# A change to a kernel

A Trainium2 kernel in raw Bass. Each change is traced through the code before it is run; then its result is given, and at the end why.

## The inputs

From the reference program:

~~~python
kernel_name = 'mk_adaln_ffn_d2_seqx_r4_cb9d26'
~~~

The reference program's inputs, by name, type and shape:

~~~text
x: float32 [4, 512, 256]
cond_8: float32 [4, 8]
L0_cond_weight: float32 [8, 256, 256]
L0_cond_mask: float32 [256, 256]
L0_cond_bias: float32 [256]
L0_ffn_router_w: float32 [8, 256]
L0_ffn_expert_weights: float32 [8, 256, 256]
L1_cond_W_base: float32 [256, 256]
L1_cond_b_base: float32 [256]
L1_cond_As: float32 [8, 16, 256]
L1_cond_Bs: float32 [8, 256, 16]
L1_ffn_gate_w: float32 [256, 8]
L1_ffn_exp_gate: float32 [8, 256, 352]
L1_ffn_exp_up: float32 [8, 256, 352]
L1_ffn_exp_down: float32 [8, 352, 256]
L1_ffn_sh_gate: float32 [2, 256, 352]
L1_ffn_sh_up: float32 [2, 256, 352]
L1_ffn_sh_down: float32 [2, 352, 256]
~~~

## The kernel

This version passes the check below. Parts that the changes do not touch are left out, as marked.

~~~python
from contextlib import ExitStack
import concourse.bass as bass
from concourse import mybir
ALU = mybir.AluOpType
ACT = mybir.ActivationFunctionType
AX = mybir.AxisListType
F32 = mybir.dt.float32
F16 = mybir.dt.float16
I32 = mybir.dt.int32
P = 128
HI, LO = 0, 1
PASSES = ((HI, HI), (LO, HI), (HI, LO))
SWB = 64.0
SH0 = SWB
SX = 8.0
SW = 64.0
SWC = 32.0
SH1 = SX * SWC
SA = 512.0
# ... lines 20 to 31 stand in the diff
    TPB = S // P
    PAIRS = E // 2
    PW = 2 * D
    NEXP, WE = w1.shape[1:]
    FT = 3
    F = (WE - FT * D) // (2 * KT)
    FS = [min(P, F - P * f) for f in range(FT)]
    SHARED = NEXP - E
    FLAT = NEXP * WE
    NP = NT
    PIECE = FLAT // NP
    K_TOP = 2
    TILES = (N * K_TOP + E * (P - 1)) // P
# ... lines 45 to 47 left out
    SF = SHARED * F
    REST = SF % P
    ST = SF // P + 1
# ... lines 51 to 59 stand in the diff
    results = nc.dram_tensor("results", (P + K_TOP * N, D), F32).ap()
    with ExitStack() as ctx:
        def sb(name, shape, dt, where=ctx):
            return where.enter_context(nc.sbuf_tensor(name, shape, dt))
        def sem(name):
            return ctx.enter_context(nc.semaphore(name))
        def flat(ap):
            return ap.rearrange("p a b -> p (a b)")
        xrow = sb("xrow", [P, NT, ROW], F16)
        hs = sb("hs", [P, 2, KT, N], F16)
        x1 = sb("x1", [P, NT, D], F32)
        w1s = sb("w1s", [P, 2, FLAT], F16)
# ... lines 72 to 78 stand in the diff
        ident = sb("ident", [P, P], F32)
        ident16 = sb("ident16", [P, P], F16)
        before = sb("before", [P, P], F16)
        ones16 = sb("ones16", [P, P], F16)
        zrow = sb("zrow", [P, ROW], F16)
# ... lines 84 to 102 left out
        exp_warm = sb("exp_warm", [1, 1], F32)
        warm = sb("warm", [P, 512], F16)
        xs = xrow[:, :, 0:2 * D].rearrange("p t (a k n) -> p t a k n", a=2, k=KT)
        place = xrow[:, :, 2 * D:ROW].bitcast(I32)
# ... lines 107 to 113 stand in the diff
        second = ExitStack()
        piece = sb("piece", [P, 2, PIECE], F32, second)
        la = sb("la", [P, D], F32, second)
        lb = sb("lb", [P, D], F32, second)
        lbw = sb("lbw", [P, 2, D], F32, second)
# ... lines 119 to 125 left out
        rT = sb("rT", [P, 2, 2, KT, P], F16)
        ract = sb("ract", [P, 2, 2, F], F16)
        aT = sb("aT", [P, 2, FT, 2, P], F16)
        yb = sb("yb", [P, 2, D], F32)
# ... lines 130 to 136 stand in the diff
                .rearrange("p (k w) -> p k w", k=KT) for hl in range(2) for n in range(2)]
# ... lines 138 to 172 stand in the diff
            "s_exq",
            "s_exp",
            "s_r0",
# ... lines 176 to 215 left out
            "s_scaled",
            "s_add1",
            "s_cmb",
# ... lines 219 to 225 stand in the diff
        s_row = [sem(f"s_row{c}") for c in range(2)]
        s_ids = [sem(f"s_ids{c}") for c in range(2)]
# ... lines 228 to 233 stand in the diff
            o = k * 2 * SF + (g * full + f * P if f < ST - 1 else 2 * full)
            return w1s[:, hl, o:o + (P if f < ST - 1 else 2 * REST)]
        def w_dn(hl, f):
            o = KT * 2 * SF + f * D
            return w1s[0:SR[f], hl, o:o + D]
        def chunk(c, hl):
            return xs[:, c * TPB:(c + 1) * TPB, hl].rearrange("p t k n -> p k t n")
        def side(i):
            return (i + i // EARLY) % 2
        def h_bank(i):
            return bank[(i + 4) % 6 if i < B * KT else 4 + i % 2]
# ... lines 245 to 252 left out
        def run_tiles(eng, step, ahead):
# ... lines 254 to 257 left out
                step(j * 2 + 3, 1)
                step(j * 2 + 4, 0)
            for s in range(3 + 2 * pairs, TILES + 1):
# ... lines 261 to 282 stand in the diff
            sp.dma_start(wb_in[:], wbase).then_inc(sm["s_lw"], 16)
            for i in range(NP):
                if i >= 2:
                    sp.wait_ge(sm["s_pclo"], i - 1)
                sp.dma_start(piece[:, i % 2], w1_flat[:, i * PIECE:(i + 1) * PIECE]).then_inc(s_piece[i], 16)
                if i == 0:
                    sp.wait_ge(sm["s_const"], 1)
                if i >= 2:
                    first, end = ((i + n - 2) * TILES // (NP - 2) for n in range(2))
                    sp.dma_start(slot_rows[first * P:end * P, :].rearrange("(i p) w -> p i w", p=P),
                                 zrow[:].unsqueeze(1).to_broadcast([P, end - first, ROW])).then_inc(sm["s_zero"], 16)
            def load(i, par):
                sp.dma_start(rows[:, par], slot_rows[bass.ds(i * P, P), :]).then_inc(s_row[par], 16)
            def step(s, par):
                if known(s + 4):
                    sp.wait_ge(sm["s_ra"], s + 3)
                    load(s + 4, par)
                if known(s):
                    if again(s):
                        sp.wait_ge(s_put[par], landed(s - 2, par))
                    sp.dma_start(ids[:, par:par + 1].bitcast(F16),
                                 slot_rows[bass.ds(s * P, P), 2 * D:ROW]).then_inc(s_ids[par], 16)
            sp.wait_ge(sm["s_scat"], 16 * K_TOP * NT)
# ... lines 306 to 308 left out
            sp.wait_ge(s_put[0], 16 * ((TILES + 1) // 2))
            sp.wait_ge(s_put[1], 16 * (TILES // 2))
# ... lines 311 to 315 left out
            for t in range(0, NT, 2):
                sp.wait_ge(sm["s_acc"], t + 2)
                sp.wait_ge(sm["s_cmb"], t + 2)
                sp.dma_start(out[:, t:t + 2], x1[:, t:t + 2]).then_inc(sm["s_out"], 16)
            sp.wait_ge(sm["s_out"], 16 * TWO)
        @block.gpsimd
        def _(pool):
            done = [0]
            def link(ins):
                done[0] += 1
                ins.then_inc(sm["s_pool"], 1)
                pool.wait_ge(sm["s_pool"], done[0])
# ... lines 328 to 337 left out
            nc.gpsimd.memset(sel16[:], 0.0)
            link(nc.gpsimd.memset(ones16[:], 1.0))
            nc.gpsimd.affine_select(out=ident16[:], in_=ones16[:], compare_op=ALU.is_equal, fill=0.0, base=0,
# ... lines 341 to 356 stand in the diff
                                        w1s[:, HI, i * PIECE:(i + 1) * PIECE], ALU.subtract).then_inc(sm["s_pclo"], 1)
            pool.wait_ge(sm["s_zero"], 16 * (NP - 2))
            pool.wait_ge(sm["s_idx"], 1)
# ... lines 360 to 376 left out
            for t in range(NT):
                c, q = t // TPB, t % TPB
                if t % TPB == 0 and c != B - 1:
                    pool.wait_ge(sm["s_acc"], (c + 1) * TPB)
                pool.wait_ge(sm["s_scaled"], t + 1)
                nc.gpsimd.tensor_tensor(x1[:, t], x1[:, t], yg[c][:, 0, q], ALU.add).then_inc(sm["s_add1"], 1)
        @block.scalar
        def _(act):
            def h_hi(layer, c):
                act.wait_ge(sm["s_bsc"], 1)
                for o in range(KT):
                    i = layer * B * KT + c * KT + o
# ... lines 389 to 437 stand in the diff
                act.wait_ge(sm["s_tr"], m + 1)
                nc.scalar.activation(xs[:, 2 * m:2 * m + 2, HI], turned(), ACT.Copy, scale=SX).then_inc(sm["s_trhi"], 1)
            def copy_rows(c, tiles=(0, TPB - 1)):
                for t in range(c * TPB + tiles[0], c * TPB + tiles[1] + 1):
                    act.wait_ge(sm["s_rt"], t + 1)
                    nc.scalar.activation(xrow[:, t, 0:2 * D], bank16[4 + t % 2][:, 0:2 * D],
                                         ACT.Copy).then_inc(sm["s_rows"], 1)
            def split_piece(i):
                act.wait_ge(s_piece[i], 16)
                nc.scalar.activation(w1s[:, HI, i * PIECE:(i + 1) * PIECE], piece[:, i % 2], ACT.Copy,
                                     scale=SW).then_inc(sm["s_pchi"], 1)
                act.wait_ge(sm["s_pchi"], i + 1)
                nc.scalar.activation(piece[:, i % 2], piece[:, i % 2], ACT.Copy, scale=SW).then_inc(sm["s_pcsc"], 1)
            def wl_hi(b):
# ... lines 452 to 459 stand in the diff
                if m >= 1:
                    tr_hi(m - 1)
                if m < B:
                    wl_hi(m)
                if m == 0:
                    act.wait_ge(sm["s_comb"], 2 * E)
# ... lines 466 to 473 stand in the diff
                if m >= 3 and m % 2 == 1:
                    copy_rows((m - 3) // 2)
                split_piece(2 * m + 1)
            def shared_act(i):
                c, f, p = i // ST, i % ST, side(i)
                M = SR[f]
                gate = bank[2 * p][0:P] if f < ST - 1 else bank[2 * p][REST:2 * REST]
# ... lines 481 to 485 left out
                nc.scalar.activation(sil[0:M, p], gate, ACT.Silu, scale=1.0 / (SH1 * SW)).then_inc(sm["s_sil"], 1)
# ... lines 487 to 493 left out
                if f == 0 and c >= 2:
                    act.wait_ge(sm["s_dn"], (c - 1) * TPB)
                nc.scalar.activation(acts[0:M, c % 2, f, HI], prod[0:M, p], ACT.Copy).then_inc(sm["s_ahi"], 1)
# ... lines 497 to 503 stand in the diff
                    act.wait_ge(sm["s_rg"], i + 1)
                    if again(i):
                        act.wait_ge(sm["s_rprod"], i - 1)
                    nc.scalar.activation(sil[:, q, 0:F], bank[2 * q][:, 0:F], ACT.Silu,
                                         scale=1.0 / (SH1 * SW)).then_inc(sm["s_rsil"], 1)
# ... lines 509 to 511 left out
                    nc.scalar.activation(ract[:, q, HI], prod[:, q, 0:F], ACT.Copy).then_inc(sm["s_rhi"], 1)
                i = s - 1
                if known(i):
# ... lines 515 to 517 left out
                    nc.scalar.activation(yb[:, q], bank[6 + q][:, 0:D], ACT.Copy).then_inc(sm["s_ry"], 1)
# ... lines 519 to 521 left out
            for i in range(EARLY, B * ST):
                shared_act(i)
                for c in SCALED.get(i, ()):
                    act.wait_ge(s_yg[c], 16 * K_TOP)
                    act.wait_ge(sm["s_w1"], 1)
                    for t in range(c * TPB, (c + 1) * TPB):
                        y = yg[c][:, 0, t % TPB]
                        nc.scalar.activation(y, y, ACT.Copy, scale=W1[:, t:t + 1]).then_inc(sm["s_scaled"], 1)
        @block.vector
        def _(dve):
            done = [0]
            def link(ins):
                done[0] += 1
                ins.then_inc(sm["s_dve"], 1)
                dve.wait_ge(sm["s_dve"], done[0])
            def h_lo(layer, c):
                for o in range(KT):
                    i = layer * B * KT + c * KT + o
                    dve.wait_ge(sm["s_hhi"], i + 1)
                    nc.vector.scalar_tensor_tensor(hs[:, LO, o, c * S:(c + 1) * S], h_bank(i)[:],
# ... lines 542 to 596 stand in the diff
                return a.unsqueeze(1).to_broadcast([P, NT, E])
            def top(src, best, onehot, tiles):
                h = tiles.stop - tiles.start
                link(nc.vector.tensor_reduce(best[:, tiles], src, AX.X, ALU.max))
# ... lines 601 to 605 left out
            def largest(tiles):
                top(lg[:, tiles], M1, oh1, tiles)
                nc.vector.tensor_tensor(ex[:, tiles], lg[:, tiles], each(M1, tiles),
                                        ALU.subtract).then_inc(sm["s_exq"], 1)
            def second(tiles):
# ... lines 611 to 618 stand in the diff
                link(nc.vector.scalar_tensor_tensor(S2[:, tiles], SUM[:, tiles], EPS_TOPK, S2[:, tiles], ALU.mult,
                                                    ALU.add))
                link(nc.vector.reciprocal(REC[:, tiles], S2[:, tiles]))
                link(nc.vector.tensor_scalar(REC[:, tiles], REC[:, tiles], 1.0 / (SH0 * SW), None, ALU.mult))
                link(nc.vector.tensor_tensor(coef[:, tiles], t1[:, tiles], each(REC, tiles), ALU.mult))
                link(nc.vector.tensor_tensor(t1[:, tiles], t1[:, tiles], coef[:, tiles], ALU.mult))
                link(nc.vector.tensor_reduce(S2[:, tiles], t1[:, tiles], AX.X, ALU.add))
# ... lines 626 to 645 stand in the diff
                                               ALU.mult, ALU.subtract).then_inc(sm["s_trlo"], 1)
            def lora_scaled(b):
                if b >= 2:
                    dve.wait_ge(sm["s_lora"], b - 1)
                nc.vector.tensor_scalar(lbw[:, b % 2], lb[:], ercol[:, b:b + 1], LORA_SCALE * SWC, ALU.mult,
                                        ALU.mult).then_inc(sm["s_lbw"], 1)
            def wl_sum(b):
                dve.wait_ge(sm["s_lora"], b + 1)
                nc.vector.scalar_tensor_tensor(wl[:, b % 2], wb_in[:], SWC, bank[7][:], ALU.mult,
                                               ALU.add).then_inc(sm["s_wlf"], 1)
                if b + 1 < B:
                    lora_scaled(b + 1)
            def wl_lo(b):
                dve.wait_ge(sm["s_wlhi"], b + 1)
                nc.vector.tensor_tensor(flat(wls[:, b, LO]), wl[:, b % 2], flat(wls[:, b, HI]),
                                        ALU.subtract).then_inc(sm["s_wllo"], 1)
            dve.wait_ge(sm["s_lw"], 48)
# ... lines 663 to 669 stand in the diff
                    n = 2 * (m * PAIRS + j)
                    for h in range(2):
                        e = 2 * j + h
                        for a in range(2):
# ... lines 674 to 678 left out
                            nc.vector.scalar_tensor_tensor(x1[:, t], bank[(n + a) % 4][:, h * D:(h + 1) * D],
                                                           coef[:, t, e:e + 1], x1[:, t], ALU.mult,
# ... lines 681 to 686 stand in the diff
                        wl_sum(m)
                    if j == 2 and m >= 1:
# ... lines 689 to 703 stand in the diff
                link(nc.vector.reciprocal(REC, S2))
                link(nc.vector.tensor_scalar(REC, REC, 1.0 / (SA * SW), None, ALU.mult))
                link(nc.vector.tensor_tensor(coef[:], t1[:], each(REC, ALL), ALU.mult))
                link(nc.vector.tensor_tensor(t1[:], oh1[:], coef[:], ALU.mult))
                link(nc.vector.tensor_reduce(W1, t1[:], AX.X, ALU.add))
                link(nc.vector.tensor_tensor(t1[:], oh2[:], coef[:], ALU.mult))
                nc.vector.tensor_reduce(W2, t1[:], AX.X, ALU.add).then_inc(sm["s_w1"], 1)
# ... lines 711 to 729 left out
            def tile_experts():
# ... lines 731 to 735 left out
                for n, first_tile in enumerate((2, 3, 5, 6)):
                    tiles = te[:, first_tile:first_tile + 2 * LOOPS - 1:2]
                    ins = nc.vector.tensor_copy(te4[:, :, n], tiles)
                ins.then_inc(sm["s_idx"], 1)
            def combine(t):
                c, q = t // TPB, t % TPB
                dve.wait_ge(sm["s_add1"], t + 1)
                nc.vector.scalar_tensor_tensor(x1[:, t], yg[c][:, 1, q], W2[:, t:t + 1], x1[:, t],
                                               ALU.mult, ALU.add).then_inc(sm["s_cmb"], 1)
            def shared_dve(i):
# ... lines 746 to 752 left out
                nc.vector.scalar_tensor_tensor(prod[0:M, p], up, SA / (SH1 * SW), sil[0:M, p], ALU.mult,
                                               ALU.mult).then_inc(sm["s_prod"], 1)
# ... lines 755 to 757 left out
                nc.vector.tensor_tensor(acts[0:M, c % 2, f, LO], prod[0:M, p], acts[0:M, c % 2, f, HI],
                                        ALU.subtract).then_inc(sm["s_alo"], 1)
# ... lines 760 to 785 left out
            def step(s, par):
                i, q = s - 1, 1 - par
                if known(i):
# ... lines 789 to 794 left out
                    nc.vector.tensor_copy(aT[0:FS[n], q, n].rearrange("p a n -> p (a n)").bitcast(F32),
                                          bank[5][0:FS[n], n * P:FT * P]).then_inc(sm["s_rcx"], 1)
                i = s + 2
                if known(i):
# ... lines 799 to 801 left out
                    nc.vector.tensor_copy(rT[:, par].rearrange("p a k n -> p (a k n)").bitcast(F32),
                                          bank[4][:, 0:D]).then_inc(sm["s_rx"], 1)
                i = s + 1
                if known(i):
                    dve.wait_ge(sm["s_ru"], i + 1)
                    dve.wait_ge(sm["s_rsil"], i + 1)
                    nc.vector.scalar_tensor_tensor(prod[:, q, 0:F], bank[2 * q + 1][:, 0:F], SA / (SH1 * SW),
                                                   sil[:, q, 0:F], ALU.mult, ALU.mult).then_inc(sm["s_rprod"], 1)
                    dve.wait_ge(sm["s_rhi"], i + 1)
                    nc.vector.tensor_tensor(ract[:, q, LO], prod[:, q, 0:F], ract[:, q, HI],
                                            ALU.subtract).then_inc(sm["s_rlo"], 1)
# ... lines 813 to 829 left out
        def _(pe):
            def group(out_ap, terms, s=None):
                for i, (l, r) in enumerate(terms):
                    mm = nc.tensor.matmul(out_ap, l, r, start=(i == 0), stop=(i == len(terms) - 1))
                if s is not None:
                    mm.then_inc(sm[s], 1)
                return mm
# ... lines 837 to 859 stand in the diff
                for t in range(c * TPB, (c + 1) * TPB):
# ... lines 861 to 876 stand in the diff
                if b >= 1:
                    pe.wait_ge(sm["s_wlf"], b)
                for k in range(KT):
                    mm = nc.tensor.matmul(bank[7][:, k * D:(k + 1) * D], la[:, k * P:(k + 1) * P], lbw[:, b % 2],
                                          start=True, stop=True)
                mm.then_inc(sm["s_lora"], 1)
            def transposes(m):
# ... lines 884 to 890 stand in the diff
                    for k in range(KT):
                        o = (a * KT + k) * P
                        mm = nc.tensor.transpose(bank[6][:, o:o + P], x1[:, 2 * m + a, k * P:(k + 1) * P], ident[:])
                mm.then_inc(sm["s_tr"], 1)
            def token_rows(c, tiles):
                for t in range(c * TPB + tiles[0], c * TPB + tiles[1] + 1):
                    if t >= c * TPB + 2:
                        pe.wait_ge(sm["s_rows"], t - 1)
                    for a in range(2):
                        for k in range(KT):
                            o = (a * KT + k) * P
                            mm = nc.tensor.transpose(bank16[4 + t % 2][:, o:o + P], hs[:, a, k, t * P:(t + 1) * P],
                                                     ident16[:])
                    mm.then_inc(sm["s_rt"], 1)
            def layer1_input(c):
                pe.wait_ge(sm["s_trlo"], (c + 1) * TPB // 2)
# ... lines 907 to 913 stand in the diff
                        pe.wait_ge(sm["s_w0lo"], j + 1)
                        if j < 2:
                            pe.wait_ge(sm["s_hlo"], (j + 2) * KT)
                    for a in range(2):
# ... lines 918 to 920 left out
                        t = 2 * m + a
                        group(bank[n % 4][:], [(hs[:, x, k, t * P:(t + 1) * P], w0s[:, y, k, j * PW:(j + 1) * PW])
# ... lines 923 to 932 stand in the diff
                        c = (m - 3) // 2
                        if j == 0:
                            layer1_input(c)
                        if j == 2:
                            pe.wait_ge(sm["s_hlo"], (B + c + 1) * KT)
# ... lines 938 to 943 left out
            def down(c, parts=(range(ST),)):
                for part in parts:
                    pe.wait_ge(sm["s_alo"], c * ST + part[-1] + 1)
                    for q in range(TPB):
                        if part[0] == 0:
# ... lines 949 to 951 left out
                            else:
                                pe.wait_ge(sm["s_acc"], (c - 1) * TPB + q + 1)
                        for f in part:
                            for n, (a, b) in enumerate(PASSES):
                                mm = nc.tensor.matmul(bank[4 + q][:, 0:D],
                                                      acts[0:SR[f], c % 2, f, a, q * P:(q + 1) * P], w_dn(b, f),
                                                      start=(f == 0 and n == 0), stop=(f == ST - 1 and n == 2))
                        if part[-1] == ST - 1:
                            mm.then_inc(sm["s_dn"], 1)
            def gate_up(i, between=None):
# ... lines 962 to 968 left out
                for g in range(2 if f < ST - 1 else 1):
                    if g and between is not None:
                        transposes(between)
                    mm = group(bank[2 * p + g][0:P if f < ST - 1 else 2 * REST],
                               [(w_gu(a, k, g, f), hs[:, b, k, c * S:(c + 1) * S])
                                for k in range(KT) for a, b in PASSES])
                mm.then_inc(sm["s_gu"], 1)
            def ranks():
# ... lines 977 to 982 left out
                for t in range(NT, 2 * NT):
                    mm = nc.tensor.matmul(bank[6][:, NT * E:NT * E + E], ones16[:], sel[:, t * E:(t + 1) * E],
                                          start=(t == NT), stop=(t == 2 * NT - 1))
                mm.then_inc(sm["s_rank"], 1)
# ... lines 987 to 1006 left out
            def step(s, par, down_at, gate_at):
                q = 1 - par
                i = s + 2
                if known(i):
# ... lines 1011 to 1013 left out
                    for a in range(2):
                        for k in range(KT):
                            o = (a * KT + k) * P
                            mm = nc.tensor.transpose(bank16[4][:, o:o + P], rows[:, par, o:o + P], ident16[:])
                    mm.then_inc(sm["s_ra"], 1)
# ... lines 1019 to 1027 left out
                if known(i):
                    pe.wait_ge(sm["s_rlo"], i + 1)
                    for f in range(FT):
                        for a in range(2):
                            o = (2 * f + a) * P
                            mm = nc.tensor.transpose(bank16[5][0:FS[f], o:o + P],
                                                     ract[:, par, a, f * P:f * P + FS[f]], ident16[:])
                    mm.then_inc(sm["s_rc"], 1)
# ... lines 1036 to 1042 left out
            pe.wait_ge(sm["s_acc"], TPB + 1)
# ... lines 1044 to 1064 left out
def kernel(x, cond_8, L0_cond_weight, L0_cond_mask, L0_cond_bias, L0_ffn_router_w, L0_ffn_expert_weights,
           L1_cond_W_base, L1_cond_b_base, L1_cond_As, L1_cond_Bs, L1_ffn_gate_w, L1_ffn_exp_gate,
           L1_ffn_exp_up, L1_ffn_exp_down, L1_ffn_sh_gate, L1_ffn_sh_up, L1_ffn_sh_down):
    import numpy as np
    import concourse.bacc as bacc
    from concourse.bass_utils import run_bass_kernel_spmd
    Bb, S, D = x.shape
# ... lines 1072 to 1077 stand in the diff
        n = wg.shape[0]
        gu = np.concatenate([wg, wu], axis=2).reshape(n, KT, P, 2 * F).transpose(2, 0, 1, 3).reshape(P, n, -1)
        ft = -(-F // P)
        dn = np.zeros((n, ft * P, D), wd.dtype)
        dn[:, :F] = wd
        dn = dn.reshape(n, ft, P, D).transpose(2, 0, 1, 3).reshape(P, n, -1)
        return np.concatenate([gu, dn], axis=2)
    def side_by_side(wg, wu, wd):
# ... lines 1086 to 1090 left out
        return np.concatenate([w.reshape(-1, P, w.shape[1]).transpose(1, 0, 2).reshape(P, -1)
                               for w in (gu, dn)], axis=1)
    x = np.asarray(x)
    tok = x.reshape(N, D)
    c = np.asarray
# ... lines 1096 to 1106 stand in the diff
        "w0": by_k(c(L0_ffn_expert_weights).transpose(1, 0, 2).reshape(D, E * D)),
        "wbase": by_k(c(L1_cond_W_base).T).reshape(P, KT * D),
        "bias1": np.ascontiguousarray(c(L1_cond_b_base).reshape(KT, P).T),
        "lora_a": c(L1_cond_As).reshape(E * R, D),
# ... lines 1111 to 1118 left out
    build_program(nc, out=out, **aps)
    r = run_bass_kernel_spmd(nc, [ins], core_ids=[0])
    return r.results[0]["out"].reshape(P, N // P, D).transpose(1, 0, 2).reshape(Bb, S, D)
~~~

## The check

Each version is built for the chip and then run in the instruction-level simulator with its race detector on. The run must end, and the outputs must be finite and agree with the reference within bounds. A version can fail by a data race, a semaphore race, a deadlock, NaN or inf, wrong values, a read of memory that it has not written, or a refusal by the build. The simulator fills memory that was never written with NaN and refuses most reads of bytes that still belong to an earlier tile. The race detector takes semaphore waits and drains, with what follows from them, as order. Queue order serves between TensorE's matmuls and transposes, except in the row-tile case below; on another engine it does not order a compute instruction's write after an earlier compute instruction's read, whatever the distance. It also counts as data races, when nothing orders them, two engines on one PSUM bank and 32-partition quadrant, reads included; two matmuls from different row tiles of one tiling mode into one bank and quadrant; and two Pool instructions in which different Q7 cores both read or both write the same 16 partitions, the cores being counted from each operand's start partition. A wait on an engine's compute instruction covers its earlier compute instructions. Most reads of SBUF or PSUM bytes last written under another tensor's name are refused, padding included.

## Change 1, to the kernel above

~~~diff
--- before.py
+++ after.py
@@ -20,12 +20,13 @@
 LORA_SCALE = 2.0
 EPS_TOPK = 1e-6
 FAR = 1e30
-def build_program(nc, cond_row, cond_er, xT, x, wc, mask, bias0, router, w0, wbase, bias1, lora_a, lora_b,
+def build_program(nc, cond_gt, cond_er, xT, x, wc, mask, bias0, router, w0, wbase, bias1, lora_a, lora_b,
                   gate, w1, out):
     _, KT, N = xT.shape
     D = KT * P
     B = cond_er.shape[1]
-    G = wc.shape[1]
+    GH, TQ = wc.shape[1:3]
+    Q = P // TQ
     E = gate.shape[2]
     S = N // B
     NT = N // P
@@ -51,9 +52,8 @@
     SR = [P] * (ST - 1) + [REST]
     EARLY = 3 * ST
     DOWN = {ST + 1: 0, EARLY - 1: 1, EARLY + 1: 2}
-    WARM = 9
+    WARM = 14
     SCALED = {EARLY + 1: (0, 1), EARLY + 3: (2,), B * ST - 1: (3,)}
-    G2 = G - 2
     ROW = 2 * D + 2
     w1_flat = w1.rearrange("p e w -> p (e w)")
     slot_rows = nc.dram_tensor("slot_rows", (TILES * P, ROW), F16).ap()
@@ -72,7 +72,9 @@
         wls = sb("wls", [P, B, 2, KT, D], F16)
         rs = sb("rs", [P, 2, 2, KT, E], F16)
         rin = sb("rin", [P, 2, KT, E], F32)
-        ycol = sb("ycol", [P, B * G], F32)
+        ycol = sb("ycol", [P, GH * B], F32)
+        stack = sb("stack", [P, Q], F32)
+        mix = sb("mix", [P, GH * B, Q], F32)
         ercol = sb("ercol", [P, B], F32)
         b_in = sb("b_in", [P, 2, KT], F32)
         b_sc = sb("b_sc", [P, 2, KT], F32)
@@ -107,7 +109,6 @@
         l0 = ExitStack()
         w0s = sb("w0s", [P, 2, KT, E * D], F16, l0)
         first = ExitStack()
-        wbs = sb("wbs", [P, B, 2, KT, D], F16, first)
         mask_in = sb("mask_in", [P, KT * D], F32, first)
         wacc = sb("wacc", [P, B, KT * D], F32, first)
         first.close()
@@ -130,7 +131,7 @@
         yg0 = sb("yg0", [P, K_TOP, TPB, D], F32)
         acts = sb("acts", [P, 2, ST, 2, S], F16)
         ids = sb("ids", [P, 2], I32)
-        wc_in = x1[:].rearrange("p a b -> p (a b)").rearrange("p (g w) -> p g w", g=G)
+        wc_in = x1[:].rearrange("p a b -> p (a b)").rearrange("p (h q w) -> p h q w", h=GH, q=TQ)
         w0_in = [w1s[:, hl, FLAT - (n + 1) * 2 * KT * PW:FLAT - n * 2 * KT * PW].bitcast(F32)
                  .rearrange("p (k w) -> p k w", k=KT) for hl in range(2) for n in range(2)]
         x_in = [w1s[:, hl, FLAT - 4 * KT * PW - (n + 1) * 2 * KT * S:FLAT - 4 * KT * PW - n * 2 * KT * S].bitcast(F32)
@@ -138,35 +139,27 @@
         YW = 2 * K_TOP * TPB * D
         yg = [yg0[:]] + [w1s[:, HI, FLAT - (n + 1) * YW:FLAT - n * YW].bitcast(F32)
                          .rearrange("p (k t d) -> p k t d", k=K_TOP, t=TPB) for n in range(B - 1)]
-        diag_at = FLAT - 4 * KT * PW - 4 * KT * S - 2 * 2 * G * P
-        diag = w1s[:, HI, diag_at:diag_at + 2 * 2 * G * P].bitcast(F32).rearrange("p (b g m) -> p b g m", b=2, g=G)
         bank = [ctx.enter_context(nc.psum_tensor(f"bank{i}", [P, 512], F32)) for i in range(8)]
         bank16 = [b[:].bitcast(F16) for b in bank]
         names = (
             "s_y",
             "s_mask",
             "s_small",
-            "s_xm",
             "s_lw",
             "s_zero",
             "s_const",
             "s_pool",
             "s_dve",
             "s_warm",
-            "s_diag",
-            "s_wbp",
+            "s_mix",
+            "s_mixed",
             "s_wacc",
-            "s_wbhi",
-            "s_wblo",
-            "s_xhi",
-            "s_xlo",
             "s_rsp",
             "s_bsc",
             "s_h",
             "s_hhi",
             "s_hlo",
             "s_w0hi",
-            "s_w0sc",
             "s_w0lo",
             "s_log",
             "s_lg",
@@ -219,7 +212,8 @@
             "s_out",
         )
         sm = {n: sem(n) for n in names}
-        s_wc = [sem(f"s_wc{c}") for c in range(4)]
+        s_wc = [sem(f"s_wc{c}") for c in range(2 * GH)]
+        s_x1 = [sem(f"s_x1{c}") for c in range(2)]
         s_xin = [sem(f"s_xin{c}") for c in range(B)]
         s_w0in = [sem(f"s_w0in{c}") for c in range(PAIRS)]
         s_piece = [sem(f"s_piece{c}") for c in range(NP)]
@@ -228,6 +222,8 @@
         s_put = [sem(f"s_put{c}") for c in range(2)]
         s_yg = [sem(f"s_yg{c}") for c in range(B)]
         SMALL = 16 * 5
+        PARTS = [slice(0, TPB), slice(TPB, 2 * TPB), slice(2 * TPB, NT)]
+        ALL = slice(0, NT)
         block = ctx.enter_context(nc.Block())
         def w_gu(hl, k, g, f):
             full = SF - REST
@@ -261,22 +257,27 @@
                 step(s, s % 2)
         @block.sync
         def _(sp):
-            sp.dma_start(ycol[:], cond_row.partition_broadcast(P).rearrange("p a n -> p (a n)")).then_inc(sm["s_y"], 16)
-            for i in range(4):
-                sp.dma_start(wc_in[:, 2 * i:2 * i + 2, :], wc[:, 2 * i:2 * i + 2, :]).then_inc(s_wc[i], 16)
+            sp.dma_start(ycol[:], cond_gt).then_inc(sm["s_y"], 16)
+            half = TQ // 2
+            for i in range(2 * GH):
+                h, q = i // 2, i % 2 * half
+                sp.dma_start(wc_in[:, h, q:q + half], wc[:, h, q:q + half]).then_inc(s_wc[i], 16)
             sp.dma_start(mask_in[:], mask).then_inc(sm["s_mask"], 16)
-            sp.dma_start(b_in[:, 0], bias0).then_inc(sm["s_small"], 16)
-            sp.dma_start(b_in[:, 1], bias1).then_inc(sm["s_small"], 16)
-            sp.dma_start(rin[:, 0], router).then_inc(sm["s_small"], 16)
-            sp.dma_start(rin[:, 1], gate).then_inc(sm["s_small"], 16)
-            sp.dma_start(ercol[:], cond_er).then_inc(sm["s_small"], 16)
-            for c in range(B):
+            def load_x(c):
                 sp.dma_start(x_in[c], xT[:, :, c * S:(c + 1) * S]).then_inc(s_xin[c], 16)
-            for c in range(B):
-                sp.dma_start(w0_in[c], w0[:, :, c * PW:(c + 1) * PW]).then_inc(s_w0in[c], 16)
-            sp.wait_ge(sm["s_wacc"], 3)
-            sp.wait_ge(sm["s_wbp"], 1)
-            sp.dma_start(x1[:], x).then_inc(sm["s_xm"], 16)
+            def load_w0(j):
+                sp.dma_start(w0_in[j], w0[:, :, j * PW:(j + 1) * PW]).then_inc(s_w0in[j], 16)
+            load_x(0)
+            load_x(1)
+            load_w0(0)
+            load_x(2)
+            load_x(3)
+            load_w0(1)
+            sp.wait_ge(sm["s_mixed"], B)
+            sp.dma_start(x1[:, 0:TPB], x[:, 0:TPB]).then_inc(s_x1[0], 16)
+            load_w0(2)
+            load_w0(3)
+            sp.dma_start(x1[:, TPB:NT], x[:, TPB:NT]).then_inc(s_x1[1], 16)
             sp.wait_ge(sm["s_h"], B * KT)
             sp.dma_start(la[:], lora_a).then_inc(sm["s_lw"], 16)
             sp.dma_start(lb[:], lora_b).then_inc(sm["s_lw"], 16)
@@ -341,16 +342,6 @@
                                     pattern=[[-1, P]], channel_multiplier=1)
             nc.gpsimd.affine_select(out=before[:], in_=ones16[:], compare_op=ALU.is_gt, fill=0.0, base=0,
                                     pattern=[[1, P]], channel_multiplier=-1).then_inc(sm["s_const"], 1)
-            def x_lo(c):
-                pool.wait_ge(sm["s_xhi"], c + 1)
-                nc.gpsimd.tensor_tensor(chunk(c, LO), x_in[c].rearrange("p k (t n) -> p k t n", n=P),
-                                        chunk(c, HI), ALU.subtract).then_inc(sm["s_xlo"], 1)
-            for c in range(B):
-                x_lo(c)
-            for j in range(PAIRS):
-                pool.wait_ge(sm["s_w0sc"], j + 1)
-                nc.gpsimd.tensor_tensor(w0s[:, LO, :, j * PW:(j + 1) * PW], w0_in[j],
-                                        w0s[:, HI, :, j * PW:(j + 1) * PW], ALU.subtract).then_inc(sm["s_w0lo"], 1)
             for i in range(NP):
                 pool.wait_ge(sm["s_pcsc"], i + 1)
                 nc.gpsimd.tensor_tensor(w1s[:, LO, i * PIECE:(i + 1) * PIECE], piece[:, i % 2],
@@ -389,49 +380,32 @@
                     act.wait_ge(sm["s_h"], i + 1)
                     nc.scalar.activation(hs[:, HI, o, c * S:(c + 1) * S], h_bank(i)[:], ACT.Identity,
                                          bias=b_sc[:, layer, o:o + 1]).then_inc(sm["s_hhi"], 1)
-            def x_hi(c):
-                act.wait_ge(s_xin[c], 16)
-                nc.scalar.activation(chunk(c, HI), x_in[c].rearrange("p k (t n) -> p k t n", n=P),
-                                     ACT.Copy).then_inc(sm["s_xhi"], 1)
-            def wb_hi(b):
-                act.wait_ge(sm["s_wacc"], b + 1)
-                nc.scalar.activation(flat(wbs[:, b, HI]), wacc[:, b], ACT.Copy).then_inc(sm["s_wbhi"], 1)
             def w0_hi(j):
                 act.wait_ge(s_w0in[j], 16)
                 nc.scalar.activation(w0s[:, HI, :, j * PW:(j + 1) * PW], w0_in[j], ACT.Copy,
                                      scale=SW).then_inc(sm["s_w0hi"], 1)
-                act.wait_ge(sm["s_w0hi"], j + 1)
-                nc.scalar.activation(w0_in[j], w0_in[j], ACT.Copy, scale=SW).then_inc(sm["s_w0sc"], 1)
-            act.wait_ge(sm["s_y"], 16)
+            act.dma_start(b_in[:, 0], bias0).then_inc(sm["s_small"], 16)
+            act.dma_start(b_in[:, 1], bias1).then_inc(sm["s_small"], 16)
+            act.dma_start(rin[:, 0], router).then_inc(sm["s_small"], 16)
+            act.dma_start(rin[:, 1], gate).then_inc(sm["s_small"], 16)
+            act.dma_start(ercol[:], cond_er).then_inc(sm["s_small"], 16)
             act.wait_ge(sm["s_pool"], 2)
-            for g in range(G):
-                for b in range(2):
-                    nc.scalar.activation(diag[:, b, g], ident[:], ACT.Copy,
-                                         scale=ycol[:, (2 + b) * G + g:(2 + b) * G + g + 1]).then_inc(sm["s_diag"], 1)
+            nc.scalar.activation(exp_warm[:], ident[0:1, 0:1], ACT.Exp)
             act.wait_ge(sm["s_small"], SMALL)
             nc.scalar.activation(rs[:, :, HI], rin[:], ACT.Copy, scale=SW).then_inc(sm["s_rsp"], 1)
-            x_hi(0)
-            x_hi(1)
-            wb_hi(0)
-            wb_hi(1)
-            x_hi(2)
-            x_hi(3)
-            wb_hi(2)
-            h_hi(0, 0)
-            wb_hi(3)
-            w0_hi(0)
-            h_hi(0, 1)
-            w0_hi(1)
-            h_hi(0, 2)
-            w0_hi(2)
-            h_hi(0, 3)
-            nc.scalar.activation(exp_warm[:], ident[0:1, 0:1], ACT.Exp)
             def exps(n, tiles, scale):
                 act.wait_ge(sm["s_exq"], n + 1)
                 nc.scalar.activation(ex[:, tiles], ex[:, tiles], ACT.Exp, scale=scale).then_inc(sm["s_exp"], 1)
-            exps(0, slice(0, NT // 2), 1.0 / (SH0 * SW))
+            h_hi(0, 0)
+            w0_hi(0)
+            h_hi(0, 1)
+            exps(0, PARTS[0], 1.0 / (SH0 * SW))
+            h_hi(0, 2)
+            w0_hi(1)
+            h_hi(0, 3)
+            w0_hi(2)
             w0_hi(3)
-            act.wait_ge(sm["s_xm"], 16)
+            act.wait_ge(s_x1[0], 16)
             def add_bias(t):
                 nc.scalar.activation(x1[:, t], x1[:, t], ACT.Identity, bias=BIAS[:, t:t + 1]).then_inc(sm["s_bias"], 1)
             def tr_hi(m):
@@ -452,8 +426,8 @@
                 act.wait_ge(sm["s_wlf"], b + 1)
                 nc.scalar.activation(flat(wls[:, b, HI]), wl[:, b % 2], ACT.Copy).then_inc(sm["s_wlhi"], 1)
             for m in range(TWO):
-                if m == 1:
-                    exps(1, slice(NT // 2, NT), 1.0 / (SH0 * SW))
+                if m == 1 or m == 2:
+                    exps(m, PARTS[m], 1.0 / (SH0 * SW))
                 if m >= 3 and m % 2 == 1:
                     h_hi(1, (m - 3) // 2)
                 split_piece(2 * m)
@@ -466,8 +440,10 @@
                     act.wait_ge(sm["s_r0"], 1)
                     add_bias(0)
                     add_bias(1)
-                if m == 3:
-                    act.wait_ge(sm["s_r0"], 2)
+                if m == 1:
+                    act.wait_ge(s_x1[1], 16)
+                if m == 1 or m == 3:
+                    act.wait_ge(sm["s_r0"], 2 + m // 2)
                 if m + 1 < TWO:
                     add_bias(2 * m + 2)
                     add_bias(2 * m + 3)
@@ -497,7 +473,7 @@
             for i in range(EARLY):
                 shared_act(i)
                 if i == ST + 1:
-                    exps(2, slice(0, NT), 1.0 / (SH1 * SW))
+                    exps(3, ALL, 1.0 / (SH1 * SW))
             def step(s, par):
                 i, q = s + 1, 1 - par
                 if known(i):
@@ -542,55 +518,35 @@
                                                    b_sc[:, layer, o:o + 1], hs[:, HI, o, c * S:(c + 1) * S],
                                                    ALU.add, ALU.subtract).then_inc(sm["s_hlo"], 1)
             def masked(b):
-                src = bank[7][:] if b == 3 else wacc[:, b]
-                nc.vector.scalar_tensor_tensor(wacc[:, b], src, SWB, mask_in[:], ALU.mult,
+                dve.wait_ge(sm["s_mixed"], b + 1)
+                nc.vector.scalar_tensor_tensor(wacc[:, b], bank[b][:], SWB, mask_in[:], ALU.mult,
                                                ALU.mult).then_inc(sm["s_wacc"], 1)
-            def wb_lo(b):
-                dve.wait_ge(sm["s_wbhi"], b + 1)
-                nc.vector.tensor_tensor(flat(wbs[:, b, LO]), wacc[:, b], flat(wbs[:, b, HI]),
-                                        ALU.subtract).then_inc(sm["s_wblo"], 1)
+            def w0_lo(j):
+                dve.wait_ge(sm["s_w0hi"], j + 1)
+                cols = slice(j * PW, (j + 1) * PW)
+                nc.vector.scalar_tensor_tensor(w0s[:, LO, :, cols], w0_in[j], SW, w0s[:, HI, :, cols],
+                                               ALU.mult, ALU.subtract).then_inc(sm["s_w0lo"], 1)
             nc.vector.memset(warm[:], 0.0).then_inc(sm["s_warm"], 1)
+            dve.wait_ge(sm["s_pool"], 2)
+            link(nc.vector.tensor_reduce(stack[:], ident[:].rearrange("p (q m) -> p m q", m=Q), AX.X, ALU.add))
             dve.wait_ge(sm["s_y"], 16)
-            for g in range(G):
-                if g % 2 == 0:
-                    dve.wait_ge(s_wc[g // 2], 16)
-                for b in range(2):
-                    y = ycol[:, b * G + g:b * G + g + 1]
-                    if g == 0:
-                        ins = nc.vector.tensor_scalar(wacc[:, b], wc_in[:, g], y, None, ALU.mult)
-                    else:
-                        dve.wait_ge(sm["s_dve"], done[0] - 1)
-                        ins = nc.vector.scalar_tensor_tensor(wacc[:, b], wc_in[:, g], y, wacc[:, b], ALU.mult, ALU.add)
-                    ins.then_inc(sm["s_dve"], 1)
-                    done[0] += 1
-            dve.wait_ge(sm["s_dve"], done[0])
+            nc.vector.tensor_tensor(mix[:], stack[:].unsqueeze(1).to_broadcast([P, GH * B, Q]),
+                                    ycol[:].unsqueeze(2).to_broadcast([P, GH * B, Q]),
+                                    ALU.mult).then_inc(sm["s_mix"], 1)
             dve.wait_ge(sm["s_mask"], 16)
             masked(0)
-            masked(1)
             dve.wait_ge(sm["s_small"], SMALL)
             nc.vector.tensor_scalar(b_sc[:, 0], b_in[:, 0], SH0, None, ALU.mult)
             nc.vector.tensor_scalar(b_sc[:, 1], b_in[:, 1], SH1, None, ALU.mult).then_inc(sm["s_bsc"], 1)
-            wb_lo(0)
+            masked(1)
             dve.wait_ge(sm["s_rsp"], 1)
             nc.vector.scalar_tensor_tensor(rs[:, :, LO].rearrange("p a k e -> p a (k e)"),
                                            rin[:].rearrange("p a k e -> p a (k e)"), SW,
                                            rs[:, :, HI].rearrange("p a k e -> p a (k e)"),
                                            ALU.mult, ALU.subtract).then_inc(sm["s_rsp"], 1)
-            wb_lo(1)
-            for g in range(G2, G):
-                y = ycol[:, 2 * G + g:2 * G + g + 1]
-                if g == G2:
-                    link(nc.vector.tensor_scalar(wacc[:, 2], wc_in[:, g], y, None, ALU.mult))
-                else:
-                    link(nc.vector.scalar_tensor_tensor(wacc[:, 2], wc_in[:, g], y, wacc[:, 2], ALU.mult, ALU.add))
-            dve.wait_ge(sm["s_wbp"], 1)
-            link(nc.vector.tensor_tensor(wacc[:, 2], wacc[:, 2], bank[6][:], ALU.add))
             masked(2)
             masked(3)
-            wb_lo(2)
             h_lo(0, 0)
-            wb_lo(3)
-            h_lo(0, 1)
             def each(a, tiles):
                 return a[:, tiles].unsqueeze(2).to_broadcast([P, tiles.stop - tiles.start, E])
             def per_expert(a):
@@ -611,8 +567,8 @@
                 link(nc.vector.scalar_tensor_tensor(t2[:, tiles], oh1[:, tiles], -FAR, lg[:, tiles], ALU.mult, ALU.add))
                 top(t2[:, tiles], M2, oh2, tiles)
                 link(nc.vector.tensor_tensor(t1[:, tiles], oh1[:, tiles], oh2[:, tiles], ALU.add))
-            def shares0(half, tiles):
-                dve.wait_ge(sm["s_exp"], half + 1)
+            def shares0(part, tiles):
+                dve.wait_ge(sm["s_exp"], part + 1)
                 link(nc.vector.tensor_tensor(t1[:, tiles], ex[:, tiles], t1[:, tiles], ALU.mult))
                 link(nc.vector.tensor_reduce(S2[:, tiles], t1[:, tiles], AX.X, ALU.add))
                 link(nc.vector.tensor_reduce(SUM[:, tiles], ex[:, tiles], AX.X, ALU.add))
@@ -626,20 +582,21 @@
                 link(nc.vector.reciprocal(SUM[:, tiles], SUM[:, tiles]))
                 nc.vector.scalar_tensor_tensor(BIAS[:, tiles], S2[:, tiles], SH0 * SW, SUM[:, tiles], ALU.mult,
                                                ALU.mult).then_inc(sm["s_r0"], 1)
-            def take_logits(layer, half, tiles):
-                dve.wait_ge(sm["s_log"], 4 if layer else half + 1)
+            def take_logits(layer, part, tiles):
+                dve.wait_ge(sm["s_log"], 5 if layer else part + 1)
                 at = bank[6 + layer][:, tiles.start * E:tiles.stop * E].rearrange("p (t e) -> p t e", e=E)
                 ins = nc.vector.tensor_copy(lg[:, tiles], at)
                 ins.then_inc(sm["s_lg"], 1)
-                dve.wait_ge(sm["s_lg"], 2 * layer + half + 1)
-            HALVES = [slice(0, NT // 2), slice(NT // 2, NT)]
-            ALL = slice(0, NT)
+                dve.wait_ge(sm["s_lg"], 3 * layer + part + 1)
             dve.wait_ge(sm["s_const"], 1)
-            take_logits(0, 0, HALVES[0])
+            take_logits(0, 0, PARTS[0])
+            h_lo(0, 1)
+            w0_lo(0)
+            largest(PARTS[0])
+            second(PARTS[0])
+            shares0(0, PARTS[0])
             h_lo(0, 2)
-            largest(HALVES[0])
-            second(HALVES[0])
-            shares0(0, HALVES[0])
+            w0_lo(1)
             def tr_lo(m):
                 dve.wait_ge(sm["s_trhi"], m + 1)
                 nc.vector.scalar_tensor_tensor(xs[:, 2 * m:2 * m + 2, LO], turned(), SX, xs[:, 2 * m:2 * m + 2, HI],
@@ -663,7 +620,7 @@
             lora_scaled(0)
             for m in range(TWO):
                 if m == 0:
-                    dve.wait_ge(sm["s_xm"], 16)
+                    dve.wait_ge(s_x1[0], 16)
                 else:
                     dve.wait_ge(sm["s_bias"], 2 * m + 2)
                 for j in range(PAIRS):
@@ -681,6 +638,13 @@
                                                            ALU.add).then_inc(sm["s_comb"], 1)
                     if m == 0 and j == 0:
                         h_lo(0, 3)
+                        w0_lo(2)
+                    if m == 0 and j == 1:
+                        w0_lo(3)
+                    if m == 1 and j == 2:
+                        shares0(1, PARTS[1])
+                    if m == 3 and j == 1:
+                        shares0(2, PARTS[2])
                     if j == 0 and m >= 3 and m % 2 == 1:
                         h_lo(1, (m - 3) // 2)
                     if j == 1 and m < B:
@@ -689,15 +653,13 @@
                         tr_lo(m - 1)
                 if m < B:
                     wl_lo(m)
-                if m == 0:
-                    take_logits(0, 1, HALVES[1])
-                    largest(HALVES[1])
-                if m == 1:
-                    second(HALVES[1])
-                if m == 2:
-                    shares0(1, HALVES[1])
+                if m < 2:
+                    take_logits(0, m + 1, PARTS[m + 1])
+                    largest(PARTS[m + 1])
+                if m == 0 or m == 2:
+                    second(PARTS[1 + m // 2])
             def shares1():
-                dve.wait_ge(sm["s_exp"], 3)
+                dve.wait_ge(sm["s_exp"], 4)
                 link(nc.vector.tensor_tensor(t1[:], oh1[:], oh2[:], ALU.add))
                 link(nc.vector.tensor_tensor(t1[:], ex[:], t1[:], ALU.mult))
                 link(nc.vector.tensor_reduce(S2, t1[:], AX.X, ALU.add))
@@ -837,23 +799,29 @@
             pe.wait_ge(sm["s_warm"], 1)
             for _ in range(WARM):
                 nc.tensor.matmul(bank[0][:], warm[:, 0:P], warm[:], start=True, stop=True)
-            for g in range(G):
-                if g % 2 == 0:
-                    pe.wait_ge(s_wc[g // 2], 16)
-                for b in range(2):
-                    if b == 1 or g < G2:
-                        pe.wait_ge(sm["s_diag"], 2 * g + b + 1)
-                        mm = nc.tensor.matmul(bank[6 + b][:], diag[:, b, g], wc_in[:, g], start=(g == 0),
-                                              stop=(g == (G - 1 if b else G2 - 1)))
-            mm.then_inc(sm["s_wbp"], 1)
-            def project(layer, c):
-                w = wbs if layer == 0 else wls
+            pe.wait_ge(sm["s_mix"], 1)
+            for h in range(GH):
+                pe.wait_ge(s_wc[2 * h], 16)
+                pe.wait_ge(s_wc[2 * h + 1], 16)
+                for b in range(B):
+                    for q in range(TQ):
+                        mm = nc.tensor.matmul(bank[b][q * Q:(q + 1) * Q, :], mix[:, h * B + b], wc_in[:, h, q],
+                                              start=(h == 0), stop=(h == GH - 1))
+                    if h == GH - 1:
+                        mm.then_inc(sm["s_mixed"], 1)
+            def project0(c):
                 for o in range(KT):
-                    i = layer * B * KT + c * KT + o
+                    i = c * KT + o
                     if i >= 6:
-                        pe.wait_ge(sm["s_hlo"], i - 5 if i < B * KT else i - 1)
+                        pe.wait_ge(sm["s_hlo"], i - 5)
+                    group(h_bank(i)[:], [(wacc[:, c, k * D + o * P:k * D + (o + 1) * P], x_in[c][:, k])
+                                         for k in range(KT)], "s_h")
+            def project1(c):
+                for o in range(KT):
+                    i = B * KT + c * KT + o
+                    pe.wait_ge(sm["s_hlo"], i - 1)
                     group(h_bank(i)[:].rearrange("p (t n) -> p t n", n=P),
-                          [(w[:, c, a, k, o * P:(o + 1) * P], xs[:, c * TPB:(c + 1) * TPB, b, k])
+                          [(wls[:, c, a, k, o * P:(o + 1) * P], xs[:, c * TPB:(c + 1) * TPB, b, k])
                            for k in range(KT) for a, b in PASSES], "s_h")
             def logits(layer, c):
                 pe.wait_ge(sm["s_hlo"], (layer * B + c + 1) * KT)
@@ -861,16 +829,15 @@
                     mm = group(bank[6 + layer][:, t * E:(t + 1) * E],
                                [(hs[:, a, k, t * P:(t + 1) * P], rs[:, layer, b, k, :])
                                 for k in range(KT) for a, b in PASSES])
-                if c % 2 == 1:
+                if c % 2 == 1 or (layer == 0 and c == 0):
                     mm.then_inc(sm["s_log"], 1)
             for c in range(B):
-                pe.wait_ge(sm["s_xlo"], c + 1)
-                pe.wait_ge(sm["s_wblo"], c + 1)
-                project(0, c)
+                pe.wait_ge(s_xin[c], 16)
+                pe.wait_ge(sm["s_wacc"], (1, 2, 4, 4)[c])
+                project0(c)
                 if c == 1:
                     pe.wait_ge(sm["s_rsp"], 2)
-                    pe.wait_ge(sm["s_wacc"], 3)
-                if c == 1 or c == 2:
+                if c >= 1:
                     logits(0, c - 1)
             def lora(b):
                 pe.wait_ge(sm["s_lbw"], b + 1)
@@ -884,7 +851,7 @@
                 pe.wait_ge(sm["s_comb"], (m + 1) * 2 * E)
                 if m == 0:
                     pe.wait_ge(sm["s_bias"], 2)
-                    pe.wait_ge(sm["s_lg"], 2)
+                    pe.wait_ge(sm["s_lg"], 3)
                 else:
                     pe.wait_ge(sm["s_trlo"], m)
                 for a in range(2):
@@ -907,7 +874,7 @@
                 pe.wait_ge(sm["s_wllo"], c + 1)
                 if c >= 1:
                     pe.wait_ge(sm["s_rows"], c * TPB)
-                project(1, c)
+                project1(c)
             for m in range(TWO):
                 for j in range(PAIRS):
                     if m == 0:
@@ -923,10 +890,8 @@
                                                for k in range(KT) for x, y in PASSES], "s_ffn")
                     if m < B and j == (m == 0):
                         lora(m)
-                    if m == 0 and j in (1, 2):
-                        if j == 1:
-                            pe.wait_ge(sm["s_lg"], 1)
-                        logits(0, j + 1)
+                    if m == 0 and j == 1:
+                        logits(0, B - 1)
                     if j == 1 and m >= 1:
                         transposes(m - 1)
                     if m >= 3 and m % 2 == 1:
@@ -1072,6 +1037,7 @@
     N, KT = Bb * S, D // P
     E, R, _ = L1_cond_As.shape
     F = L1_ffn_exp_gate.shape[2]
+    TQ = 4
     def by_k(a):
         return np.ascontiguousarray(a.reshape(KT, P, -1).transpose(1, 0, 2))
     def swiglu_rows(wg, wu, wd):
@@ -1096,11 +1062,13 @@
     shared = side_by_side(c(L1_ffn_sh_gate), c(L1_ffn_sh_up), c(L1_ffn_sh_down))
     routed = swiglu_rows(c(L1_ffn_exp_gate), c(L1_ffn_exp_up), c(L1_ffn_exp_down)).reshape(P, -1)
     ins = {
-        "cond_row": c(cond_8).reshape(1, -1),
+        "cond_gt": np.ascontiguousarray(np.repeat(c(cond_8).T.reshape(2, E // 2, Bb), P // TQ, axis=1)
+                                        .transpose(1, 0, 2).reshape(P, -1)),
         "cond_er": np.ascontiguousarray(np.repeat(c(cond_8).T, R, axis=0)),
         "xT": by_k(tok.T),
         "x": np.ascontiguousarray(tok.reshape(N // P, P, D).transpose(1, 0, 2)),
-        "wc": np.ascontiguousarray(c(L0_cond_weight).reshape(E, D, KT, P).transpose(3, 0, 2, 1).reshape(P, E, KT * D)),
+        "wc": np.ascontiguousarray(c(L0_cond_weight).reshape(2, E // 2, D, KT, TQ, P // TQ)
+                                   .transpose(1, 5, 0, 4, 3, 2).reshape(P, 2, TQ, KT * D)),
         "mask": by_k(c(L0_cond_mask).T).reshape(P, KT * D),
         "bias0": np.ascontiguousarray(c(L0_cond_bias).reshape(KT, P).T),
         "router": by_k(c(L0_ffn_router_w).T),
~~~

### Trace

1. Hunks in order.
- Signature: `cond_gt`; `GH, TQ`, `Q = P // TQ`. The host reshape gives GH=2, TQ=4, Q=32.
- `WARM` 14; `G2`, `wbs`, `diag` removed; `ycol` [P, GH*B], new `stack` [P,32] and `mix` [P,8,32]; `wc_in` viewed as (h q w) over `x1`.
- Semaphores: new `s_mix`, `s_mixed`, `s_x1[2]`; `s_wc` has 4; `PARTS` added.
- SP: `x1` loaded in two parts after `s_mixed`; small loads move to the ACT queue.
- Pool loses `x_lo` and the w0 low split. ACT loses `x_hi`, `wb_hi`, `diag`, the in-place w0 scale; `exps` runs in three parts.
- DVE: `masked` reads `bank[b]`; `w0_lo` added; `s_log`, `s_lg`, `s_exp` counts change.
- PE: mixing matmuls into banks 0-3 by quadrant; fp32 `project0`; `logits` moved.
- Host layouts of `cond_gt` and `wc`.

2. Sizes. B=4 (`(1, 2, 4, 4)[c]`), bank width 512 gives S=512 and KT*D=512, so D=256, KT=2, TPB=4, NT=16, TWO=8, E=8, PAIRS=4. `x1` holds 4096 floats = 2*4*512. PARTS = 0:4, 4:8, 8:16.

3. Mix values. `stack[p,m]` = 1 where p%32 = m. A `wc` partition is (e', j), holding expert 4h+e' and input row q*32+j. `cond_gt[p, h*B+b]` = cond[b, 4h+e']. The matmul output row m of quadrant q sums over e' at j=m, and over h by accumulation. The result equals the old weighted sum in the old layout.

4. Accumulation flags. Four groups share `bank[b]`, each with `start=(h == 0)`. The Trainium skill, PSUM — Partial Sum Buffer, states that `first_mm` clears bits only on the quadrants written and that groups in different quadrants are independent. Each group writes 32 partitions from q*32, so h=1 adds properly. All have K=128, so one row tile. Output start partitions 0/32/64/96 are the listed column positions; the builder's handling of 96 with fp32 operands is not printed.

5. Banks 0-3 against `project0`. `h_bank(i)` for i=0..7 is 4,5,0,1,2,3,4,5. c=1 writes banks 0,1 after `s_wacc`>=2, c=2 writes banks 2,3 after `s_wacc`>=4, so `masked` has finished each read. i=6,7 wait `s_hlo`>=1,2, which follow `s_hhi`. `masked(b)` waits `s_mixed`>=b+1, raised by the last matmul into that bank. SP overwrites `x1` only after `s_mixed`>=4.

6. `wacc` aliasing. SP loads `la`, `lb` after `s_h`>=8, when all `project0` reads of `wacc` are done. `mask_in` reads end at `s_wacc`=4, which precedes project0(2). The piece DMAs into `second` follow the same wait in SP's stream.

7. `s_log` increments on PE: logits(0,0)→1, (0,1)→2, (0,2) none, (0,3)→3, layer 1 c=1→4, c=3→5. The waits part+1 and 5 match. `s_lg`: parts give 1,2,3, the layer 1 wait is 3+0+1=4. `s_exp`: 1,2,3,4 matches `shares1` waiting 4.

8. Bank 6, first read. PE order: project0(1), logits(0,0) [`s_hlo`>=2], project0(2), logits(0,1) [`s_hlo`>=4]. DVE order: h_lo(0,0), take_logits(0,0), h_lo(0,1). `s_hlo` reaches 4 only from h_lo(0,1), which comes after `dve.wait_ge(sm["s_lg"], 1)`. The copy of part 0 is therefore complete before logits(0,1) and logits(0,2) write bank 6, which covers the removed `pe.wait_ge(sm["s_lg"], 1)`.

9. Bank 6, second read. Can `take_logits(0, 1, PARTS[1])` overlap `logits(0, B - 1)`? The read stands at the end of DVE's m=0 trip and waits only `s_log`>=2. logits(0,3) is issued at PE m=0, j=1 and raises `s_log` to 3. A later PE increment seen by DVE would cover it. The DVE combines at m=0, j=2 and j=3 read the groups that PE issues after logits(0,3); their wait on `s_ffn` lies in lines 674-678, left out. The printed `wl_sum` waits `s_lora`>=1, but `lora(0)` is issued at j==1 just before logits(0,3), so it does not cover it. The `s_ffn` wait is the only printed producer count for those banks, and a wait on a later PE instruction covers earlier ones, so for groups n=4..7 it orders logits(0,3) before the read. logits(0,2) precedes every FFN group as well. Bank 6 is next written by transposes(0), behind `s_lg`>=3.

10. Deadlock test, early phase. ACT: h_hi(0,0), w0_hi(0), h_hi(0,1), exps(0) [`s_exq`>=1], h_hi(0,2). DVE `largest` follows w0_lo(0) [`s_w0hi`>=1] and h_lo(0,1), both fed before exps(0). logits(0,2) needs `s_hlo`>=6 from h_lo(0,2), reached after shares0. FFN j=0 waits `s_w0lo`>=1 and `s_hlo`>=4; j=1 waits `s_hlo`>=6; logits(0,3) waits `s_hlo`>=8, from h_lo(0,3) after DVE j=0. w0_lo(2) and w0_lo(3) come before PE j=2,3 are needed by DVE. No cycle arises.

11. Deadlock test, loop. DVE ends m=0 with `s_exq`=2; ACT m=1 exps(1); DVE m=1 needs `s_bias`>=4, given in ACT m=0; shares0(1) after j=2 gives `s_r0`=2. Before that ACT m=1 runs tr_hi(0), which waits `s_tr`>=1. transposes(0) waits `s_lg`>=3. `s_lg`=3 comes from take_logits(0,2), under `if m < 2` at the end of DVE's m=1 trip.

12. Following that. PE issues transposes(0) at m=1, j=1 and stalls on `s_lg`>=3 before the groups of j=2 and j=3. Within DVE's m=1 trip, `if j == 2 and m >= 1: tr_lo(m - 1)` waits `dve.wait_ge(sm["s_trhi"], 1)`. `s_trhi` comes from tr_hi(0), which waits `s_tr`>=1, which only transposes(0) raises. DVE thus stops at j=2 at the latest, before `take_logits(0, 2, PARTS[2])`. Count of `s_lg` by then: part 0 before the loop, part 1 at the end of m=0, total 2. The placement `if j == 1 and m >= 1: transposes(m - 1)` and the `if m == 0` wait inside `transposes` are both printed. In the old code the second and last layer 0 read stood at the end of m=0, so the wait for 2 was met. The layer 1 increment lies later on DVE and cannot help. The cycle is PE → `s_lg`=3 → DVE end of m=1 → `s_trhi` → ACT → `s_tr` → PE, built from printed lines only, on every schedule.

13. Remaining places before the stall. `w0_lo` reads `w0_in[j]` after `s_w0hi`, which follows the DMA wait. The pieces overwrite `w1s` regions of `w0_in` much later in the loop; piece 0..2 fall at the start of `w1s`, away from the staged inputs at its end. ACT m=0 adds bias to tiles 2,3, inside `x1[:, 0:4]`, covered by `s_x1[0]`. `ident` is read after `s_pool`>=2, as before; lines 328-337 are left out. `exp_warm` is not read. The xrow rows lose their early writer, but tr_hi and tr_lo write `xs` before project1 reads it. `stack` is ordered before `mix` by `link`.

14. Weighing. No race or unwritten read was found ahead of the stall; step 9 rests on an unprinted wait, and a build refusal of the column-tiled fp32 matmul is not shown by the printed lines. The cycle of step 12 is certain: transposes(0) at PE m=1, j=1 waits for `s_lg`>=3, which DVE raises only after tr_lo(0), itself dependent on that transpose. The forecast is a deadlock in trip m=1.

Verdict before the run: it deadlocks (chance of passing: 3 in 100).

### Result

The version deadlocked.

~~~text
DeadlockException: Deadlock detected!
simulate(): machine quiescent with 54 timeline(s) still parked — deadlock:
  core 0 I-1315: parked on SemWait { wait: SyncWait { sync_type: semaphore, id: 125, ant_name: Some("s_ffn"), wait_mode: sem_ge_imm, wait_value: Some(13), wait_reg: None }, receive_overhead_ns: 11 }
  core 0 I-2358: parked on SemWait { wait: SyncWait { sync_type: semaphore, id: 120, ant_name: Some("s_lg"), wait_mode: sem_ge_imm, wait_value: Some(3), wait_reg: None }, receive_overhead_ns: 29 }
~~~

## Trying a fix

Step 12 found this cycle. The tensor queue is parked on `s_lg`>=3 inside `transposes(0)`; the vector queue on `s_ffn`>=13, group n=12 (m=1, j=2), one wait before `tr_lo(0)`. A repair must take part 2 before that point; lowering the wait would overwrite its unread logits.

~~~diff
--- before.py
+++ after.py
@@ -654,6 +654,8 @@
                 if m < B:
                     wl_lo(m)
+                if m == 0:
+                    take_logits(0, 1, PARTS[1])
+                    take_logits(0, 2, PARTS[2])
                 if m < 2:
-                    take_logits(0, m + 1, PARTS[m + 1])
                     largest(PARTS[m + 1])
                 if m == 0 or m == 2:
~~~

`s_log` reaches 3 in the tensor queue's m=0 trip, so both copies finish and `s_lg` is 3 before `transposes(0)` needs it. Increment order and totals stay, and `largest(PARTS[2])` still reads its own columns of `lg` at the end of m=1, before `exps(2)` is due. No new space is used. The remaining risk is a race or value fault later in the run, which the deadlock hid, including in left-out lines. Chance of passing: 87 in 100.

The patched version passed the check.

The run confirms that the patch cures the deadlock and shows no second fault in the simulator; the patched version was not run on a chip. It gives up only the later place of the part 2 copy, so that DVE now waits for `s_log` 3 in its m=0 trip. In the try, "must" is too strong: moving `transposes(0)`, `tr_hi(0)` and `tr_lo(0)` behind the part 2 copy would also break the cycle (not tried). "one wait before `tr_lo(0)`" is false, since `shares0(1, PARTS[1])`, with its `s_exp` wait, also stands between. That the `s_ffn` wait is DVE's rests on left-out lines 674-678.

## Why change 1 failed

Two engines that each wait for an increment standing behind the other's wait in program order cannot go on; the rule follows from the code. Before the change the last layer 0 read stood at the end of DVE's m=0 trip and the wait in `transposes(0)` was for 2, so no m=1 work was needed.

A chip would hang too (not run): the waits are unsatisfiable on every schedule, a cause of hangs that the Trainium skill, Debugging Trainium Hangs, names.

The trace in hindsight. Step 12 decided it. The cycle it wrote out, through `s_trhi` and `s_tr`, is real but not the one reported: the message shows a stop earlier in j=2, which "at j=2 at the latest" allows. There DVE waits for `s_ffn` 13, from a group that PE issues only after its wait for `s_lg` 3, and that increment stands at the end of DVE's m=1 trip. So "Step 12 found this cycle" in the try is true only of PE's side and of where the missing `s_lg` increment stands.

Step 9 rested on the left-out `s_ffn` wait, and its words "the only printed producer count" are false, since that wait is not printed. Step 13 rested on left-out Pool lines and a `FLAT` whose value is not printed. Step 4's doubt about the column-tiled fp32 matmuls is settled for the build, since the run reached m=1. The patched version keeps the part 1 read of step 9 in place with its wait unchanged, and the checker accepts it; that settles nothing about the chip.

To carry over. When a step is split into more parts and a wait count on another engine is raised to match, find where the last increment now stands in its engine's program order. Check that nothing ahead of it waits, directly or through another engine, for work issued after the raised wait.
